# A change to a kernel

A Trainium2 kernel in raw Bass. Each change is traced through the code before it is run; then its result is given, and at the end why.

## The inputs

The reference program's inputs, by name, type and shape:

~~~text
x: float32 [2, 1024, 256]
ctx_1024: float32 [2, 64, 256]
mask_BxSxS2_ik1: int32 [2, 1024, 64]
L0_xattn_Wq: float32 [256, 256]
L0_xattn_bq: float32 [256]
L0_xattn_Wk: float32 [256, 256]
L0_xattn_bk: float32 [256]
L0_xattn_Wv: float32 [256, 256]
L0_xattn_bv: float32 [256]
L0_xattn_Wo: float32 [256, 256]
L0_xattn_bo: float32 [256]
L0_ffn_P_w: float32 [64, 256]
L0_ffn_U1: float32 [12, 64]
L0_ffn_U2: float32 [12, 64]
L0_ffn_U3: float32 [12, 64]
L0_ffn_W1: float32 [12, 256, 256]
L0_ffn_W2: float32 [12, 256, 256]
L0_ffn_b2: float32 [12, 256]
~~~

## The kernel

This version passes the check below. Parts that the changes do not touch are left out, as marked.

~~~python
from contextlib import ExitStack
import concourse.bass as bass
from concourse import mybir
ALU = mybir.AluOpType
ACT = mybir.ActivationFunctionType
AX_X = mybir.AxisListType.X
F32 = mybir.dt.float32
F32R = mybir.dt.float32r
BF16 = mybir.dt.bfloat16
I32 = mybir.dt.int32
U32 = mybir.dt.uint32
P = 128
MASKED = -2.0 ** 99
LN_EPS = 1e-5
EULER = 2.718281828459045
TOP_K = 3
def xattn_ffn_kernel(nc: bass.Bass, x, mask, ctx_t, wq_t, bq, wk_t, bk, wv_t, bv, wo_t, bo,
                     p_w, u_t, w1_t, w2_t, b2, out):
    BATCH, SEQ, D = x.shape
    KEYS = mask.shape[2]
    HEADS = 16
    DK = D // HEADS
    C = D // P
    TPB = SEQ // P
    T = BATCH * TPB
    EXPERTS = w1_t.shape[1]
    PAIRS = EXPERTS // 2
    ROUTES = 3 * EXPERTS
    HPC = P // DK
    HP = HEADS // 2
    VW = DK + 1
    CHUNKS = 2 * PAIRS
    RING = 3
    SCALE = float(DK) ** -0.5
    assert 2 * KEYS == P and C == 2 and EXPERTS % 2 == 0 and CHUNKS == T - 4
    def later(t, n):
        return not isinstance(t, int) or t >= n
    def slot1(t):
        return 0 if isinstance(t, int) and t == 0 else 2 * t - 1
    def slot2(t):
        return 2 * T - 1 if isinstance(t, int) and t == T - 1 else 2 * t + 2
    HPG = HPC // 2
    HALF = P // 2
    KBD = 7
    V_SET = KBD + 2 * BATCH
    SETUP = V_SET + 2
    ROW = 32
    SUMS = EXPERTS + 1
    BANK = (0, 1, 2, 3, 4, 6)
    ROUTE_Z, ROUTE_TOP, ROUTE_EXP, ROUTE_INDEX, ROUTE_STEPS = 1, 4, 5, 8, 14
    with ExitStack() as ctx:
        def sb(name, shape, dt=F32):
            return ctx.enter_context(nc.sbuf_tensor(name, shape, dt))
        def sem(name):
            return ctx.enter_context(nc.semaphore(name))
        x_all = sb("x_all", [P, T, D])
# ... lines 57 to 69 left out
        stage = sb("stage", [P, RING, C, 2 * D])
# ... lines 71 to 75 left out
        minus_half = sb("minus_half", [P, 1])
        eps = sb("eps", [P, 1])
# ... lines 78 to 87 left out
        kbd_l = sb("kbd_l", [P, BATCH, C, HPC, KEYS], F32R)
        v_ext = sb("v_ext", [P, BATCH, HP, 2 * VW])
        wo_h = sb("wo_h", [P, C, D], F32R)
        wo_l = sb("wo_l", [P, C, D], F32R)
        router_w = sb("router_w", [P, C, ROUTES])
        b2_hhl = sb("b2_hhl", [3 * ROW, D], F32R)
        w_h = sb("w_h", [P, CHUNKS, C, 2 * D], F32R)
        w_l = sb("w_l", [P, CHUNKS, C, 2 * D], F32R)
        bn = sb("bn", [P, 6])
        mean_var = sb("mean_var", [P, 2])
        var_eps = sb("var_eps", [P, 1])
        rstd = sb("rstd", [P, 1])
        xn = sb("xn", [P, D])
        xn_t = sb("xn_t", [P, C, P])
        q = sb("q", [P, C, P])
        q_hl = sb("q_hl", [P, C, 2, P], F32R)
        q_h = sb("q_h", [P, C, P], F32R)
        s_d = sb("s_d", [P, HEADS, KEYS])
        s_max = sb("s_max", [P, HEADS])
        prob = sb("prob", [P, HEADS, KEYS])
        prob_t = sb("prob_t", [P, HP, P])
        r_sum = sb("r_sum", [P, HEADS])
        a_n = sb("a_n", [P, D])
        a_h = sb("a_h", [P, C, P], F32R)
        a_l = sb("a_l", [P, C, P], F32R)
        xf = sb("xf", [P, D])
        xf_t = sb("xf_t", [P, C, P])
        xf_h = sb("xf_h", [P, C, P], F32R)
        xf_l = sb("xf_l", [P, C, P], F32R)
# ... lines 117 to 136 left out
        banks = ctx.enter_context(nc.psum_tensor("banks", [P, 8, 512], F32))
# ... lines 138 to 146 left out
        ps_t = banks[:, 5, 0:D].rearrange("p (c t) -> p c t", c=C)
# ... lines 148 to 150 left out
        def place_high_keys(engine, b, signal):
            engine.tensor_tensor(kbd_hh[:, b, :, :, :, :].rearrange("p c g h k -> p (c g) h k"),
                                 kt_hh[:, :, :, b * KEYS:(b + 1) * KEYS].rearrange("p c g k -> p (c g) k").unsqueeze(2)
                                 .to_broadcast([P, 2 * C, HPG, KEYS]),
                                 head_in[:, :].unsqueeze(1).unsqueeze(3).to_broadcast([P, 2 * C, HPG, KEYS]),
                                 ALU.mult).then_inc(signal, 1)
        def place_low_keys(engine, b, signal):
            engine.tensor_tensor(kbd_l[:, b, :, :, :],
                                 kt_l[:, :, b * KEYS:(b + 1) * KEYS].unsqueeze(2).to_broadcast([P, C, HPC, KEYS]),
                                 head_of[:, :].unsqueeze(1).unsqueeze(3).to_broadcast([P, C, HPC, KEYS]),
                                 ALU.mult).then_inc(signal, 1)
        def mask_keys(engine, b, signal):
            engine.wait_ge(mask_in[b], 16)
            engine.tensor_scalar(mask_bias[:, b * TPB:(b + 1) * TPB, :], mask_all[:, b * TPB:(b + 1) * TPB, :],
                                 0, MASKED, ALU.is_equal, ALU.mult).then_inc(signal, 1)
        def is_last(t):
            return isinstance(t, int) and t == T - 1
        def h_buffers(t):
            return (xf_h, xf_l) if is_last(t) else (h_h, h_l)
        def weights2(t):
            return c_new if is_last(t) else c_cur
# ... lines 172 to 184 left out
        w_split = sem("w_split")
        bn_done, stats_ready = sem("bn_done"), sem("stats_ready")
        var_ready, rstd_ready = sem("var_ready"), sem("rstd_ready")
        xn_ready = sem("xn_ready")
        xb_ready = sem("xb_ready")
        xt_done, xt_copied = sem("xt_done"), sem("xt_copied")
# ... lines 191 to 202 left out
        bn2_done, stats2_ready = sem("bn2_done"), sem("stats2_ready")
        var2_ready, rstd2_ready = sem("var2_ready"), sem("rstd2_ready")
        xf_ready, xft_done = sem("xf_ready"), sem("xft_done")
        xf_copied, xf_hi, xf_lo = sem("xf_copied"), sem("xf_hi"), sem("xf_lo")
# ... lines 207 to 225 left out
        def _(sp):
            sp.dma_start(x_all[:, 0:1, :], x_dram[0][:, 0:1, :]).then_inc(x_in[0], 16)
            sp.dma_start(wk_sb[:, :, :], rows(wk_t)).then_inc(k_in, 16)
            sp.dma_start(wq_sb[:, :, :], rows(wq_t)).then_inc(q_in, 16)
            sp.dma_start(x_all[:, 1:2, :], x_dram[0][:, 1:2, :]).then_inc(x_in[1], 16)
            sp.dma_start(mask_all[:, 0:TPB, :], mask_dram[0]).then_inc(mask_in[0], 16)
            sp.dma_start(wv_sb[:, :, :], rows(wv_t)).then_inc(v_in, 16)
            sp.dma_start(bv_sb[:, :], bv.partition_broadcast(P)).then_inc(bv_in, 16)
            sp.dma_start(bo_sb[:, :], bo.partition_broadcast(P)).then_inc(bo_in, 16)
            sp.dma_start(x_all[:, 2:TPB, :], x_dram[0][:, 2:TPB, :]).then_inc(x_in[2], 16)
            sp.dma_start(wo_sb[:, :, :], rows(wo_t)).then_inc(o_in, 16)
            sp.dma_start(pw_sb[:, :], p_w).then_inc(ffn_in, 16)
            sp.dma_start(u_sb[:, :], u_t).then_inc(ffn_in, 16)
            for i in range(3):
                sp.dma_start(b2_sb[i * ROW:i * ROW + EXPERTS, :], b2).then_inc(ffn_in, 16)
            sp.dma_start(mask_all[:, TPB:T, :], mask_dram[1]).then_inc(mask_in[1], 16)
            sp.dma_start(x_all[:, TPB:T, :], x_dram[1]).then_inc(x_in[3], 16)
            for n in range(CHUNKS):
                layer, pair = n // PAIRS, n % PAIRS
                if n >= RING:
                    sp.wait_ge(w_split, n - RING + 1)
                sp.dma_start(stage[:, n % RING, :, :],
                             w_dram[layer][:, :, pair * 2 * D:(pair + 1) * 2 * D]).then_inc(w_in[n % RING], 16)
            def store(b, j, sums):
                sp.wait_ge(acc, sums)
                sp.dma_start(out_dram[:, b, j, :], x_all[:, j + b * TPB, :]).then_inc(stored, 16)
            for b in range(BATCH):
                with sp.Fori(0, TPB if b < BATCH - 1 else TPB - 1) as j:
                    store(b, j, 2 * SUMS * j + (2 * SUMS * b * TPB + 3 * SUMS))
            store(BATCH - 1, TPB - 1, 2 * SUMS * T)
            sp.wait_ge(stored, 16 * T)
        @block.gpsimd
        def _(pool):
            pool.memset(ident[:, :], 0.0).then_inc(consts_set, 1)
            pool.memset(ones[:, :], 1.0).then_inc(consts_set, 1)
            pool.memset(head_of[:, :], 1.0).then_inc(consts_set, 1)
            pool.memset(minus_half[:, :], -0.5).then_inc(consts_set, 1)
            pool.memset(eps[:, :], LN_EPS).then_inc(consts_set, 1)
            pool.memset(euler[:, :], EULER).then_inc(consts_set, 1)
            pool.iota(iota_e[:, :], pattern=[[1, EXPERTS]], base=0, channel_multiplier=0,
# ... lines 266 to 271 left out
            pool.wait_ge(consts_set, 9)
            pool.affine_select(out=head_of[:, :], in_=head_of[:, :], compare_op=ALU.is_ge, fill=0.0, base=DK - 1,
                               pattern=[[DK, HPC]], channel_multiplier=-1).then_inc(consts_set, 1)
            pool.wait_ge(consts_set, 10)
            pool.tensor_tensor(head_in[:, :], head_of[:, 0:HPG], head_of[:, HPG:HPC], ALU.add).then_inc(consts_set, 1)
            pool.memset(b2_hhl[:, :].bitcast(F32), 0.0).then_inc(consts_set, 1)
            pool.memset(c3_hlh[:, :, :], 0.0).then_inc(consts_set, 1)
            pool.memset(v_ext[:, :, :, :], 0.0).then_inc(consts_set, 1)
            pool.wait_ge(consts_set, 14)
            for side in range(2):
                pool.memset(v_ext[side * KEYS:(side + 1) * KEYS, :, :, side * VW + DK], 1.0).then_inc(consts_set, 1)
            pool.wait_ge(consts_set, 16)
            def inverse_deviation(t, stats, var, out_sem):
                pool.wait_ge(stats, t + 1)
                pool.tensor_tensor(var_eps[:, :], mean_var[:, 1:2], eps[:, :], ALU.add).then_inc(var, 1)
                pool.wait_ge(var, t + 1)
                pool.tensor_tensor(rstd[:, :], var_eps[:, :], minus_half[:, :], ALU.pow).then_inc(out_sem, 1)
            def add_output_bias(t):
                pool.wait_ge(xn_ready, t + 1)
                pool.tensor_tensor(x_all[:, t, :], x_all[:, t, :], bo_sb[:, :], ALU.add).then_inc(xb_ready, 1)
            def split_weights(n, slot):
                pool.wait_ge(w_hi, n + 1)
                pool.tensor_tensor(w_l[:, n, :, :], stage[:, slot, :, :], w_h[:, n, :, :].bitcast(F32),
                                   ALU.subtract).then_inc(w_split, 1)
            def attention(t):
                inverse_deviation(t, stats_ready, var_ready, rstd_ready)
                add_output_bias(t - 1)
            inverse_deviation(0, stats_ready, var_ready, rstd_ready)
            inverse_deviation(1, stats_ready, var_ready, rstd_ready)
            pool.wait_ge(setup_dve, 5)
            place_low_keys(pool, 0, kbd_set)
            inverse_deviation(2, stats_ready, var_ready, rstd_ready)
            pool.wait_ge(bo_in, 16)
            add_output_bias(0)
            add_output_bias(1)
            place_low_keys(pool, 1, kbd_set)
            attention(3)
            pool.wait_ge(kt_hh_set, 4)
            place_high_keys(pool, 1, kbd_set)
            pool.wait_ge(wo_hi, 1)
            pool.tensor_tensor(wo_l[:, :, :], wo_sb[:, :, :], wo_h[:, :, :].bitcast(F32),
                               ALU.subtract).then_inc(wo_lo, 1)
            attention(4)
            mask_keys(pool, 1, mask_set)
            with pool.Fori(0, CHUNKS // RING - 1) as g:
                for r in range(RING):
                    attention(g * RING + (r + 5))
                    split_weights(g * RING + r, r)
            for n in range(CHUNKS - RING, CHUNKS):
                if n < CHUNKS - 1:
                    attention(n + 5)
                else:
                    add_output_bias(T - 1)
                    inverse_deviation(0, stats2_ready, var2_ready, rstd2_ready)
                split_weights(n, n % RING)
            def exponentials(t):
                pool.wait_ge(route, ROUTE_STEPS * t + ROUTE_EXP)
                pool.tensor_tensor(top_e[:, :], euler[:, :], top_d[:, :, :].rearrange("p r k -> p (r k)"),
                                   ALU.pow).then_inc(e_ready, 1)
            def split_c3(t):
                if is_last(t):
                    pool.wait_ge(route, ROUTE_STEPS * T)
                else:
                    pool.wait_ge(c_moved, t + 1)
                if later(t, 1):
                    pool.wait_ge(c3t_done, t)
                pool.tensor_tensor(c3_hlh[:, 0:3:2, 0:EXPERTS].bitcast(F32R),
                                   weights2(t)[:, 2:3, :].to_broadcast([P, 2, EXPERTS]),
                                   ones[:, 0:2 * EXPERTS].rearrange("p (k e) -> p k e", k=2),
                                   ALU.mult).then_inc(c3_hi, 1)
                pool.wait_ge(c3_hi, t + 1)
                pool.tensor_tensor(c3_hlh[:, 1, 0:EXPERTS], weights2(t)[:, 2, :], c3_hlh[:, 0, 0:EXPERTS],
                                   ALU.subtract).then_inc(c3_lo, 1)
            exponentials(0)
            inverse_deviation(1, stats2_ready, var2_ready, rstd2_ready)
            exponentials(1)
            split_c3(0)
            with pool.Fori(2, T) as t:
                inverse_deviation(t, stats2_ready, var2_ready, rstd2_ready)
                exponentials(t)
                split_c3(t - 1)
            split_c3(T - 1)
        @block.scalar
        def _(act):
            act.dma_start(ctx_sb[:, :, :], rows(ctx_t)).then_inc(ctx_in, 16)
            act.dma_start(bk_sb[:, :], bk).then_inc(ctx_in, 16)
            act.dma_start(bq_sb[:, :], bq).then_inc(bq_in, 16)
            def copy_xt(t):
                act.wait_ge(xt_done, t + 1)
                if later(t, 1):
                    act.wait_ge(q_done, t)
                nc.scalar.activation(xn_t[:, :, :], ps_x, ACT.Copy).then_inc(xt_copied, 1)
            def q_high(t):
                act.wait_ge(q_done, t + 1)
# ... lines 366 to 374 left out
                for group in range(2):
                    r = slice(group * HALF, (group + 1) * HALF)
                    nc.scalar.activation(q_hl[r, :, group, :], q[r, :, :], ACT.Copy).then_inc(q_hi, 1)
                nc.scalar.activation(q_h[:, :, :], q[:, :, :], ACT.Copy).then_inc(q_full, 1)
            def exp_scores(t):
                act.wait_ge(s_ready, t + 1)
                if later(t, 1):
                    act.wait_ge(pt_done, 2 * t)
                nc.scalar.activation(prob[:, :, :], s_d[:, :, :], ACT.Exp).then_inc(p_ready, 1)
            def copy_pt(t):
                if later(t, 1):
                    act.wait_ge(pv_done, t)
                for half in range(2):
                    act.wait_ge(pt_done, 2 * t + half + 1)
                    j = half * HP // 2
                    nc.scalar.activation(prob_t[:, j:j + HP // 2, :], ps_pt[:, j:j + HP // 2, :],
                                         ACT.Copy).then_inc(pt_copied, 1)
            def a_high(t):
                act.wait_ge(at_done, t + 1)
                if later(t, 1):
                    act.wait_ge(o_done, t)
                nc.scalar.activation(a_h[:, :, :], ps_a, ACT.Copy).then_inc(a_hi, 1)
            def copy_xf(t):
                act.wait_ge(xft_done, t + 1)
                if later(t, 1):
                    act.wait_ge(z_done, t)
                    act.wait_ge(xf_lo, t)
                nc.scalar.activation(xf_t[:, :, :], ps_t, ACT.Copy).then_inc(xf_copied, 1)
                act.wait_ge(xf_copied, t + 1)
                nc.scalar.activation(xf_h[:, :, :], xf_t[:, :, :], ACT.Copy).then_inc(xf_hi, 1)
            act.wait_ge(consts_set, 8)
            nc.scalar.activation(ident_b[:, :], ident[:, :], ACT.Copy).then_inc(ident_b_set, 1)
            copy_xt(0)
            act.wait_ge(setup_dve, 3)
            for group in range(2):
                for half in range(2):
                    nc.scalar.activation(kt_hh[half * HALF:(half + 1) * HALF, :, group, :].bitcast(F32R),
                                         kt[group * HALF:(group + 1) * HALF, :, :], ACT.Copy).then_inc(kt_hh_set, 1)
            act.wait_ge(bq_in, 16)
            q_high(0)
            copy_xt(1)
            q_high(1)
            exp_scores(0)
            copy_xt(2)
            act.wait_ge(o_in, 16)
            nc.scalar.activation(wo_h[:, :, :], wo_sb[:, :, :], ACT.Copy).then_inc(wo_hi, 1)
            act.wait_ge(ffn_in, 80)
            act.wait_ge(consts_set, 12)
            for i in range(3):
                r = slice(i * ROW, i * ROW + EXPERTS)
                nc.scalar.activation(b2_hhl[r, :], b2_sb[r, :], ACT.Copy).then_inc(b2_hi, 1)
            copy_pt(0)
            q_high(2)
            exp_scores(1)
            copy_xt(3)
            def attention(t):
                copy_pt(t)
                a_high(t - 1)
                q_high(t + 2)
                exp_scores(t + 1)
            def split_weights(g, r):
                act.wait_ge(w_in[r], g * 16 + 16)
                nc.scalar.activation(w_h[:, g * RING + r, :, :], stage[:, r, :, :], ACT.Copy).then_inc(w_hi, 1)
            attention(1)
            copy_xt(4)
# ... lines 440 to 457 left out
            def h_high(t):
                act.wait_ge(ht_done, t + 1)
                nc.scalar.activation(h_buffers(t)[0][:, :, :], ps_t, ACT.Copy).then_inc(h_hi, 1)
            def copy_c3t(t):
                act.wait_ge(c3t_done, t + 1)
                nc.scalar.activation(c3_t[:, :], ps_c3, ACT.Copy).then_inc(c3t_copied, 1)
            def gelu(t, acc_count):
                act.wait_ge(acc, acc_count)
                if later(t, 1):
                    act.wait_ge(ht_done, t)
                nc.scalar.activation(h[:, :], h_in[:, :], ACT.Gelu).then_inc(h_ready, 1)
            gelu(0, SUMS)
            def experts(t):
                h_high(t)
                copy_c3t(t)
                gelu(t + 1, SUMS * 2 * (t + 1))
                copy_xf(t + 2)
            experts(0)
            with act.Fori(1, T - 2) as t:
                experts(t)
            h_high(T - 2)
            copy_c3t(T - 2)
            gelu(T - 1, SUMS * 2 * (T - 1))
            h_high(T - 1)
            copy_c3t(T - 1)
        @block.vector
        def _(dve):
            def statistics(t, src, done, ready):
                dve.bn_stats(bn[:, :], src[:, t, :]).then_inc(done, 1)
                dve.wait_ge(done, t + 1)
                dve.memset(waited[:, :], 0.0)
                dve.bn_aggr(mean_var[:, :], bn[:, :]).then_inc(ready, 1)
            def normalise(t, src, dst, rstd_sem, ready):
                dve.wait_ge(rstd_sem, t + 1)
                dve.tensor_scalar(dst[:, :], src[:, t, :], mean_var[:, 0:1], rstd[:, 0:1],
                                  ALU.subtract, ALU.mult).then_inc(ready, 1)
            def stats1(t):
                statistics(t, x_all, bn_done, stats_ready)
            def normalise1(t):
                if later(t, 1):
                    dve.wait_ge(xt_done, t)
                normalise(t, x_all, xn, rstd_ready, xn_ready)
            def normalise2(t):
                dve.wait_ge(xft_done, t)
                normalise(t, x_all, xf, rstd2_ready, xf_ready)
            def q_low(t):
                dve.wait_ge(q_hi, 2 * t + 2)
                if later(t, 1):
                    dve.wait_ge(s_done, t)
                for group in range(2):
                    r = slice(group * HALF, (group + 1) * HALF)
                    other = slice((1 - group) * HALF, (2 - group) * HALF)
                    ins = dve.tensor_tensor(q_hl[other, :, group, :], q[r, :, :], q_hl[r, :, group, :].bitcast(F32),
                                            ALU.subtract)
                ins.then_inc(q_ready, 1)
            def max_scores(t):
                dve.wait_ge(s_done, t + 1)
                dve.tensor_reduce(s_max[:, :], ps_s, AX_X, ALU.max).then_inc(s_maxed, 1)
            def subtract_max(t):
                if later(t, 1):
                    dve.wait_ge(p_ready, t)
                dve.wait_ge(s_maxed, t + 1)
                dve.tensor_tensor(s_d[:, :, :], ps_s, s_max[:, :].unsqueeze(2).to_broadcast([P, HEADS, KEYS]),
                                  ALU.subtract).then_inc(s_ready, 1)
            def divide_by_sum(t):
                dve.wait_ge(pv_done, t + 1)
                pv = ps_v.rearrange("p (h v) -> p h v", v=VW)
                dve.reciprocal(r_sum[:, :], pv[:, :, DK]).then_inc(sum_rec, 1)
                dve.wait_ge(sum_rec, t + 1)
                if later(t, 1):
                    dve.wait_ge(at_done, t)
                dve.tensor_tensor(a_n[:, :].rearrange("p (h v) -> p h v", v=DK), pv[:, :, 0:DK],
                                  r_sum[:, :].unsqueeze(2).to_broadcast([P, HEADS, DK]),
                                  ALU.mult).then_inc(a_ready, 1)
            def a_low(t):
                dve.wait_ge(a_hi, t + 1)
                if later(t, 1):
                    dve.wait_ge(o_done, t)
                dve.tensor_tensor(a_l[:, :, :], ps_a, a_h[:, :, :].bitcast(F32), ALU.subtract).then_inc(a_lo, 1)
            def add_attention(t):
                dve.wait_ge(o_done, t + 1)
                dve.wait_ge(xb_ready, t + 1)
                o = ps_o_last if is_last(t) else ps_o
                dve.tensor_tensor(x_all[:, t, :], o, x_all[:, t, :], ALU.add).then_inc(x2_ready, 1)
            dve.wait_ge(x_in[0], 16)
            stats1(0)
# ... lines 544 to 551 left out
            for c in range(C):
                dve.tensor_scalar(kt[:, c, :], banks[:, 0, c * P:(c + 1) * P], bk_sb[:, c:c + 1], SCALE,
                                  ALU.add, ALU.mult).then_inc(setup_dve, 1)
            dve.wait_ge(setup_dve, 3)
            dve.tensor_copy(kt_h[:, :, :].bitcast(F32R), kt[:, :, :]).then_inc(setup_dve, 1)
            dve.wait_ge(setup_dve, 4)
            dve.tensor_tensor(kt_l[:, :, :], kt[:, :, :], kt_h[:, :, :], ALU.subtract).then_inc(setup_dve, 1)
            normalise1(1)
            dve.wait_ge(consts_set, 11)
# ... lines 561 to 566 left out
            def add_value_bias(b):
                dve.wait_ge(v_done, b + 1)
                for side in range(2):
                    r = slice(side * KEYS, (side + 1) * KEYS)
                    v = banks[r, 2 + b, 0:D].rearrange("p (j s v) -> p j s v", s=2, v=DK)[:, :, side, :]
                    bias = bv_sb[r, :].rearrange("p (j s v) -> p j s v", s=2, v=DK)[:, :, side, :]
                    dve.tensor_tensor(v_ext[r, b, :, side * VW:side * VW + DK], v, bias,
                                      ALU.add).then_inc(setup_dve, 1)
            dve.wait_ge(consts_set, 16)
            dve.wait_ge(bv_in, 16)
# ... lines 577 to 593 left out
            dve.tensor_tensor(b2_hhl[r, :], b2_sb[r, :], b2_hhl[r, :].bitcast(F32),
                              ALU.subtract).then_inc(setup_dve, 1)
            def attention(t):
                max_scores(t + 1)
                subtract_max(t + 1)
                a_low(t - 1)
                normalise1(t + 3)
                q_low(t + 2)
                divide_by_sum(t)
                add_attention(t - 1)
            attention(1)
            stats1(5)
            dve.wait_ge(x_in[3], 16)
            with dve.Fori(2, T - 4) as t:
                attention(t)
                stats1(t + 4)
            attention(T - 4)
            statistics(0, x_all, bn2_done, stats2_ready)
            def xf_low(t):
                dve.wait_ge(xf_hi, t + 1)
                dve.tensor_tensor(xf_l[:, :, :], xf_t[:, :, :], xf_h[:, :, :].bitcast(F32), ALU.subtract).then_inc(xf_lo, 1)
            def h_low(t):
                dve.wait_ge(h_hi, t + 1)
                high, low = h_buffers(t)
                dve.tensor_tensor(low[:, :, :], ps_t, high[:, :, :].bitcast(F32), ALU.subtract).then_inc(h_lo, 1)
            def find_top(t):
                n = ROUTE_STEPS * t
                dve.wait_ge(z_done, t + 1)
                dve.tensor_copy(z_sb[:, :, :].rearrange("p r e -> p (r e)"), ps_z).then_inc(route, 1)
                dve.wait_ge(route, n + ROUTE_Z)
                dve.memset(waited[:, :], 0.0)
                for r in range(3):
                    dve.max(top[:, r, :], z_sb[:, r, :]).then_inc(route, 1)
# ... lines 627 to 629 left out
                dve.tensor_tensor(top_d[:, :, :], top[:, :, 0:TOP_K],
                                  top[:, :, 0:1].to_broadcast([P, 3, TOP_K]), ALU.subtract).then_inc(route, 1)
                for r in range(3):
                    dve.max_index(top_i[:, r, :], top[:, r, :], z_sb[:, r, :]).then_inc(route, 1)
            def combine_weights(t):
                n = ROUTE_STEPS * t + ROUTE_INDEX
                dve.wait_ge(route, n)
                dve.tensor_tensor(at_e[:, :, :, :],
                                  top_i[:, :, 0:TOP_K].unsqueeze(2).to_broadcast([P, 3, EXPERTS, TOP_K]),
                                  iota_e[:, :].unsqueeze(1).unsqueeze(3).to_broadcast([P, 3, EXPERTS, TOP_K]),
                                  ALU.is_equal).then_inc(route, 1)
                dve.wait_ge(e_ready, t + 1)
                e = top_e[:, :].rearrange("p (r k) -> p r k", r=3)
                dve.tensor_reduce(e_sum[:, :], e, AX_X, ALU.add).then_inc(route, 1)
                dve.wait_ge(route, n + 2)
                dve.reciprocal(e_rec[:, :], e_sum[:, :]).then_inc(route, 1)
                dve.wait_ge(route, n + 3)
                dve.tensor_tensor(top_w[:, :, :], e, e_rec[:, :].unsqueeze(2).to_broadcast([P, 3, TOP_K]),
                                  ALU.mult).then_inc(route, 1)
                dve.wait_ge(route, n + 4)
                dve.tensor_tensor(w_at_e[:, :, :, :], at_e[:, :, :, :],
                                  top_w[:, :, :].unsqueeze(2).to_broadcast([P, 3, EXPERTS, TOP_K]),
                                  ALU.mult).then_inc(route, 1)
                dve.wait_ge(route, n + 5)
                if later(t, 1):
                    dve.wait_ge(c_moved, t)
                dve.tensor_reduce(c_new[:, :, :], w_at_e[:, :, :, :], AX_X, ALU.add).then_inc(route, 1)
            def move_weights(t):
                dve.wait_ge(route, ROUTE_STEPS * (t + 1))
                if later(t, 1):
                    dve.wait_ge(c3t_done, t)
                    dve.wait_ge(acc, SUMS * (2 * t + 1))
                dve.tensor_copy(c_cur[:, :, :], c_new[:, :, :]).then_inc(c_moved, 1)
            def sum_pair(slot, pair, weights, sums, added):
                dve.wait_ge(pair_done, PAIRS * slot + pair + 1)
                for e in (2 * pair, 2 * pair + 1):
                    product = banks[:, BANK[pair], (e % 2) * D:(e % 2 + 1) * D]
                    if pair == 0 and e >= added:
                        dve.tensor_scalar(sums[e % 2][:, :], product, weights[:, e:e + 1], None,
                                          ALU.mult).then_inc(acc, 1)
                        continue
                    if pair > 0:
                        dve.wait_ge(acc, SUMS * slot + e - 1)
                    dve.scalar_tensor_tensor(out=sums[e % 2][:, :], in0=product, scalar=weights[:, e:e + 1],
                                             in1=sums[e % 2][:, :], op0=ALU.mult, op1=ALU.add).then_inc(acc, 1)
            def last_sum(slot, sums, dst):
                dve.wait_ge(acc, SUMS * slot + EXPERTS)
                dve.tensor_tensor(dst, sums[0][:, :], sums[1][:, :], ALU.add).then_inc(acc, 1)
            def layer1_pairs(t, pairs, last=True):
                for pair in pairs:
                    if pair == 0:
                        dve.wait_ge(route, ROUTE_STEPS * (t + 1))
                    if pair == 0 and later(t, 1):
                        dve.wait_ge(h_ready, t)
                    sum_pair(slot1(t), pair, c_new[:, 0, :], sum1, 0)
                    if pair == PAIRS - 1 and last:
                        last_sum(slot1(t), sum1, h_in[:, :])
            def start_layer2(t):
                dve.wait_ge(y_done, t + 1)
                if is_last(t):
                    dve.wait_ge(acc, SUMS * slot2(t))
                dve.tensor_tensor(sum2[0][:, :], ps_y, x_all[:, t, :], ALU.add).then_inc(y_added, 1)
                dve.wait_ge(y_added, t + 1)
                if not is_last(t):
                    dve.wait_ge(c_moved, t + 1)
            def layer2_pairs(t, pairs):
                for pair in pairs:
                    sum_pair(slot2(t), pair, weights2(t)[:, 1, :], sum2, 1)
                    if pair == PAIRS - 1:
                        last_sum(slot2(t), sum2, x_all[:, t, :])
            max_scores(T - 2)
            subtract_max(T - 2)
            a_low(T - 4)
            normalise(0, x_all, xf, rstd2_ready, xf_ready)
            q_low(T - 1)
            divide_by_sum(T - 3)
            add_attention(T - 4)
            statistics(1, x_all, bn2_done, stats2_ready)
            xf_low(0)
            max_scores(T - 1)
            subtract_max(T - 1)
            a_low(T - 3)
            find_top(0)
            divide_by_sum(T - 2)
            add_attention(T - 3)
            combine_weights(0)
            normalise2(1)
            layer1_pairs(0, range(0, 2))
            a_low(T - 2)
            divide_by_sum(T - 1)
            add_attention(T - 2)
            layer1_pairs(0, range(2, 3))
            a_low(T - 1)
            layer1_pairs(0, range(3, PAIRS), last=False)
            add_attention(T - 1)
            xf_low(1)
            last_sum(0, sum1, h_in[:, :])
            find_top(1)
            move_weights(0)
            combine_weights(1)
            def experts(t, ahead=True):
                if ahead:
                    statistics(t + 2, x_all, bn2_done, stats2_ready)
                layer1_pairs(t + 1, range(0, 3))
                h_low(t)
                if ahead:
                    normalise2(t + 2)
                layer1_pairs(t + 1, range(3, PAIRS))
                start_layer2(t)
                layer2_pairs(t, range(0, 1))
                if ahead:
                    xf_low(t + 2)
                layer2_pairs(t, range(1, 4))
                if ahead:
                    find_top(t + 2)
                else:
                    h_low(t + 1)
                layer2_pairs(t, range(4, PAIRS))
                if ahead:
                    move_weights(t + 1)
                    combine_weights(t + 2)
# ... lines 751 to 757 left out
        def _(pe):
            def split_product(dst, left, right):
                (lh, ll), (rh, rl) = left, right
                terms = [(c, a, b) for c in range(C) for a, b in ((lh, rh), (ll, rh), (lh, rl))]
                for i, (c, a, b) in enumerate(terms):
                    ins = pe.matmul(dst, a(c), b(c), start=(i == 0), stop=(i == len(terms) - 1))
                return ins
            def whole(w):
                return lambda c: w[:, c, :]
            def keys_project(m):
                for c in range(C):
                    ins = pe.matmul(banks[:, 0, m * P:(m + 1) * P], wk_sb[:, c, m * P:(m + 1) * P],
                                    ctx_sb[:, c, :], start=(c == 0), stop=(c == C - 1))
                ins.then_inc(kt_done, 1)
            def values_project(b):
                pe.wait_ge(v_in, 16)
                pe.wait_ge(setup_dve, 1)
                for c in range(C):
                    ins = pe.matmul(banks[:, 2 + b, 0:D], ctx_dup[:, c, b, :, :].rearrange("p s k -> p (s k)"),
                                    wv_sb[:, c, :], start=(c == 0), stop=(c == C - 1))
                ins.then_inc(v_done, 1)
            def router_weights():
                pe.wait_ge(ffn_in, 80)
                for c in range(C):
                    ins = pe.matmul(ps_g[:, c, :], pw_sb[:, c * P:(c + 1) * P],
                                    u_sb[:, :], start=True, stop=True)
                ins.then_inc(g_done, 1)
            def transpose_x(t):
                pe.wait_ge(xn_ready, t + 1)
                if later(t, 1):
                    pe.wait_ge(xt_copied, t)
                for c in range(C):
                    ins = pe.transpose(ps_x[:, c, :], xn[:, c * P:(c + 1) * P], ident[:, :])
                ins.then_inc(xt_done, 1)
            def queries(t):
                pe.wait_ge(xt_copied, t + 1)
                if later(t, 1):
                    pe.wait_ge(q_copied, C * t)
                for m in range(C):
                    for c in range(C):
                        ins = pe.matmul(ps_q[:, m, :], wq_sb[:, c, m * P:(m + 1) * P], xn_t[:, c, :],
                                        start=(c == 0), stop=(c == C - 1))
                ins.then_inc(q_done, 1)
            def scores(t, b):
                pe.wait_ge(q_ready, t + 1)
# ... lines 803 to 805 left out
                for c in range(C):
# ... lines 807 to 811 left out
                    ins = pe.matmul(banks[:, c, :], q_h[:, c, :], kbd_l[:, b, c, :, :].rearrange("p h k -> p (h k)"),
                                    start=False, stop=True)
                ins.then_inc(s_done, 1)
            def transpose_probs(t):
                pe.wait_ge(p_ready, t + 1)
                if later(t, 1):
                    pe.wait_ge(pt_copied, 2 * t)
                for half in range(2):
                    for j in range(half * HP // 2, (half + 1) * HP // 2):
                        ins = pe.transpose(ps_pt[:, j, :], prob[:, 2 * j:2 * j + 2, :].rearrange("p h k -> p (h k)"),
                                           ident[:, :])
                    ins.then_inc(pt_done, 1)
            def weigh_values(t, b):
                if later(t, 1):
                    pe.wait_ge(a_ready, t)
                for half in range(2):
                    pe.wait_ge(pt_copied, 2 * t + half + 1)
                    for j in range(half * HP // 2, (half + 1) * HP // 2):
                        ins = pe.matmul(ps_v[:, j * 2 * VW:(j + 1) * 2 * VW], prob_t[:, j, :], v_ext[:, b, j, :],
                                        start=True, stop=True)
                ins.then_inc(pv_done, 1)
            def transpose_a(t):
                pe.wait_ge(a_ready, t + 1)
                if later(t, 1):
                    pe.wait_ge(x2_ready, t)
                else:
                    pe.wait_ge(setup_dve, V_SET + 1)
                for c in range(C):
                    ins = pe.transpose(ps_a[:, c, :], a_n[:, c * P:(c + 1) * P], ident[:, :])
                ins.then_inc(at_done, 1)
            def output_project(t):
                if isinstance(t, int) and t == 0:
                    pe.wait_ge(wo_lo, 1)
                pe.wait_ge(a_lo, t + 1)
                o = ps_o_last if is_last(t) else ps_o
                split_product(o, (whole(a_h), whole(a_l)), (whole(wo_h), whole(wo_l))).then_inc(o_done, 1)
            def transpose_xf(t):
                pe.wait_ge(xf_ready, t + 1)
                if later(t, 2):
                    pe.wait_ge(h_lo, t - 1)
                else:
                    pe.wait_ge(xf_copied if t else xt_copied, 1 if t else T)
                for c in range(C):
                    ins = pe.transpose(ps_t[:, c, :], xf[:, c * P:(c + 1) * P], ident[:, :])
                ins.then_inc(xft_done, 1)
            def logits(t):
                pe.wait_ge(xf_copied, t + 1)
                if later(t, 2):
                    pe.wait_ge(y_added, t - 1)
                elif t == 1:
                    pe.wait_ge(x2_ready, T)
                for c in range(C):
                    ins = pe.matmul(ps_z, xf_t[:, c, :], router_w[:, c, :], start=(c == 0), stop=(c == C - 1))
                ins.then_inc(z_done, 1)
            def transpose_h(t):
                pe.wait_ge(h_ready, t + 1)
                n = min(t + 2, T) if isinstance(t, int) else t + 2
                pe.wait_ge(xf_copied, n)
                for c in range(C):
                    ins = pe.transpose(ps_t[:, c, :], h[:, c * P:(c + 1) * P], ident[:, :])
                ins.then_inc(ht_done, 1)
            def transpose_c3(t):
                pe.wait_ge(c3_lo, t + 1)
                if later(t, 1):
                    pe.wait_ge(y_added, t)
                pe.transpose(ps_c3, c3_hlh[:, :, :].rearrange("p k r -> p (k r)"), ident[:, :]).then_inc(c3t_done, 1)
            def expert_bias(t):
                pe.wait_ge(c3t_copied, t + 1)
                pe.matmul(ps_y, c3_t[:, :], b2_hhl[:, :], start=True, stop=True).then_inc(y_done, 1)
            def expert_pairs(slot, pairs, left, layer):
                for pair in pairs:
                    if later(slot, 1):
                        pe.wait_ge(acc, SUMS * slot - SUMS + 2 * pair + 2)
                    n = layer * PAIRS + pair
                    split_product(banks[:, BANK[pair], :], left,
                                  (lambda c: w_h[:, n, c, :], lambda c: w_l[:, n, c, :])).then_inc(pair_done, 1)
            xf_parts, h_parts = (whole(xf_h), whole(xf_l)), (whole(h_h), whole(h_l))
            pe.wait_ge(k_in, 16)
# ... lines 890 to 912 left out
            def attention(t, b, b_next):
                scores(t + 1, b_next)
                transpose_probs(t)
                transpose_a(t - 1)
                queries(t + 2)
                weigh_values(t, b)
                output_project(t - 1)
# ... lines 920 to 934 left out
            output_project(T - 3)
            pe.wait_ge(w_split, PAIRS)
            pe.wait_ge(s_ready, T)
            pe.wait_ge(xf_lo, 1)
# ... lines 939 to 952 left out
            def experts(t, ahead=True):
                pe.wait_ge(xf_lo, t + 2)
                expert_pairs(slot1(t + 1), range(0, 3), xf_parts, 0)
                transpose_h(t)
                transpose_c3(t)
                expert_pairs(slot1(t + 1), range(3, PAIRS), xf_parts, 0)
                expert_bias(t)
                pe.wait_ge(h_lo, t + 1)
                if ahead:
                    transpose_xf(t + 2)
                expert_pairs(slot2(t), range(0, 3), h_parts, 1)
                if ahead:
                    logits(t + 2)
                else:
                    transpose_h(t + 1)
                    transpose_c3(t + 1)
                expert_pairs(slot2(t), range(3, PAIRS), h_parts, 1)
# ... lines 970 to 976 left out
_INS = ["x", "mask", "ctx_t", "wq_t", "bq", "wk_t", "bk", "wv_t", "bv", "wo_t", "bo", "p_w", "u_t", "w1_t", "w2_t", "b2"]
_OUTS = [((2, 1024, 256), "float32")]
def kernel(x, ctx_1024, mask_BxSxS2_ik1, L0_xattn_Wq, L0_xattn_bq, L0_xattn_Wk, L0_xattn_bk, L0_xattn_Wv,
# ... lines 980 to 1001 left out
    for name in _INS:
        a = _np.ascontiguousarray(laid_out[name])
        arrays[f"in_{name}_dram"] = a
        args.append(nc.dram_tensor(f"in_{name}_dram", a.shape, _mybir.dt.from_np(a.dtype), kind="ExternalInput").ap())
    for i, (shape, dtype) in enumerate(_OUTS):
        dt = _mybir.dt.from_np(_np.dtype(dtype))
        args.append(nc.dram_tensor(f"out_{i}_dram", shape, dt, kind="ExternalOutput").ap())
# ... lines 1009 to 1012 left out
~~~

## The check

Each version is built for the chip and then run in the instruction-level simulator with its race detector on. The run must end, and the outputs must be finite and agree with the reference within bounds. A version can fail by a data race, a semaphore race, a deadlock, NaN or inf, wrong values, a read of memory that it has not written, or a refusal by the build. The simulator fills memory that was never written with NaN and refuses most reads of bytes that still belong to an earlier tile.

## Change 1, to the kernel above

~~~diff
--- before.py
+++ after.py
@@ -97,6 +97,10 @@
         mean_var = sb("mean_var", [P, 2])
         var_eps = sb("var_eps", [P, 1])
         rstd = sb("rstd", [P, 1])
+        bn2 = sb("bn2", [P, 6])
+        mean_var2 = sb("mean_var2", [P, 2])
+        var_eps2 = sb("var_eps2", [P, 1])
+        rstd2 = sb("rstd2", [P, 1])
         xn = sb("xn", [P, D])
         xn_t = sb("xn_t", [P, C, P])
         q = sb("q", [P, C, P])
@@ -281,26 +285,33 @@
             for side in range(2):
                 pool.memset(v_ext[side * KEYS:(side + 1) * KEYS, :, :, side * VW + DK], 1.0).then_inc(consts_set, 1)
             pool.wait_ge(consts_set, 16)
-            def inverse_deviation(t, stats, var, out_sem):
-                pool.wait_ge(stats, t + 1)
-                pool.tensor_tensor(var_eps[:, :], mean_var[:, 1:2], eps[:, :], ALU.add).then_inc(var, 1)
-                pool.wait_ge(var, t + 1)
-                pool.tensor_tensor(rstd[:, :], var_eps[:, :], minus_half[:, :], ALU.pow).then_inc(out_sem, 1)
+            def inverse_deviation(t):
+                pool.wait_ge(stats_ready, t + 1)
+                pool.tensor_tensor(var_eps[:, :], mean_var[:, 1:2], eps[:, :], ALU.add).then_inc(var_ready, 1)
+                pool.wait_ge(var_ready, t + 1)
+                pool.tensor_tensor(rstd[:, :], var_eps[:, :], minus_half[:, :], ALU.pow).then_inc(rstd_ready, 1)
+            def inverse_deviation2(t):
+                pool.wait_ge(stats2_ready, t + 1)
+                pool.tensor_tensor(var_eps2[:, :], mean_var2[:, 1:2], eps[:, :], ALU.add).then_inc(var2_ready, 1)
+                pool.wait_ge(var2_ready, t + 1)
+                pool.tensor_tensor(rstd2[:, :], var_eps2[:, :], minus_half[:, :], ALU.pow).then_inc(rstd2_ready, 1)
             def add_output_bias(t):
                 pool.wait_ge(xn_ready, t + 1)
                 pool.tensor_tensor(x_all[:, t, :], x_all[:, t, :], bo_sb[:, :], ALU.add).then_inc(xb_ready, 1)
             def split_weights(n, slot):
                 pool.wait_ge(w_hi, n + 1)
-                pool.tensor_tensor(w_l[:, n, :, :], stage[:, slot, :, :], w_h[:, n, :, :].bitcast(F32),
-                                   ALU.subtract).then_inc(w_split, 1)
+                for c in range(C):
+                    ins = pool.tensor_tensor(w_l[:, n, c, :], stage[:, slot, c, :], w_h[:, n, c, :].bitcast(F32),
+                                             ALU.subtract)
+                ins.then_inc(w_split, 1)
             def attention(t):
-                inverse_deviation(t, stats_ready, var_ready, rstd_ready)
+                inverse_deviation(t)
                 add_output_bias(t - 1)
-            inverse_deviation(0, stats_ready, var_ready, rstd_ready)
-            inverse_deviation(1, stats_ready, var_ready, rstd_ready)
+            inverse_deviation(0)
+            inverse_deviation(1)
             pool.wait_ge(setup_dve, 5)
             place_low_keys(pool, 0, kbd_set)
-            inverse_deviation(2, stats_ready, var_ready, rstd_ready)
+            inverse_deviation(2)
             pool.wait_ge(bo_in, 16)
             add_output_bias(0)
             add_output_bias(1)
@@ -322,7 +333,8 @@
                     attention(n + 5)
                 else:
                     add_output_bias(T - 1)
-                    inverse_deviation(0, stats2_ready, var2_ready, rstd2_ready)
+                if n == CHUNKS - 2:
+                    inverse_deviation2(0)
                 split_weights(n, n % RING)
             def exponentials(t):
                 pool.wait_ge(route, ROUTE_STEPS * t + ROUTE_EXP)
@@ -343,11 +355,11 @@
                 pool.tensor_tensor(c3_hlh[:, 1, 0:EXPERTS], weights2(t)[:, 2, :], c3_hlh[:, 0, 0:EXPERTS],
                                    ALU.subtract).then_inc(c3_lo, 1)
             exponentials(0)
-            inverse_deviation(1, stats2_ready, var2_ready, rstd2_ready)
+            inverse_deviation2(1)
             exponentials(1)
             split_c3(0)
             with pool.Fori(2, T) as t:
-                inverse_deviation(t, stats2_ready, var2_ready, rstd2_ready)
+                inverse_deviation2(t)
                 exponentials(t)
                 split_c3(t - 1)
             split_c3(T - 1)
@@ -396,12 +408,10 @@
                 nc.scalar.activation(a_h[:, :, :], ps_a, ACT.Copy).then_inc(a_hi, 1)
             def copy_xf(t):
                 act.wait_ge(xft_done, t + 1)
+                nc.scalar.activation(xf_h[:, :, :], ps_t, ACT.Copy).then_inc(xf_hi, 1)
                 if later(t, 1):
                     act.wait_ge(z_done, t)
-                    act.wait_ge(xf_lo, t)
                 nc.scalar.activation(xf_t[:, :, :], ps_t, ACT.Copy).then_inc(xf_copied, 1)
-                act.wait_ge(xf_copied, t + 1)
-                nc.scalar.activation(xf_h[:, :, :], xf_t[:, :, :], ACT.Copy).then_inc(xf_hi, 1)
             act.wait_ge(consts_set, 8)
             nc.scalar.activation(ident_b[:, :], ident[:, :], ACT.Copy).then_inc(ident_b_set, 1)
             copy_xt(0)
@@ -482,24 +492,27 @@
             copy_c3t(T - 1)
         @block.vector
         def _(dve):
-            def statistics(t, src, done, ready):
-                dve.bn_stats(bn[:, :], src[:, t, :]).then_inc(done, 1)
+            def statistics(t, parts, dst, done, ready):
+                dve.bn_stats(parts[:, :], x_all[:, t, :]).then_inc(done, 1)
                 dve.wait_ge(done, t + 1)
                 dve.memset(waited[:, :], 0.0)
-                dve.bn_aggr(mean_var[:, :], bn[:, :]).then_inc(ready, 1)
-            def normalise(t, src, dst, rstd_sem, ready):
-                dve.wait_ge(rstd_sem, t + 1)
-                dve.tensor_scalar(dst[:, :], src[:, t, :], mean_var[:, 0:1], rstd[:, 0:1],
-                                  ALU.subtract, ALU.mult).then_inc(ready, 1)
+                dve.bn_aggr(dst[:, :], parts[:, :]).then_inc(ready, 1)
             def stats1(t):
-                statistics(t, x_all, bn_done, stats_ready)
+                statistics(t, bn, mean_var, bn_done, stats_ready)
+            def stats2(t):
+                statistics(t, bn2, mean_var2, bn2_done, stats2_ready)
             def normalise1(t):
                 if later(t, 1):
                     dve.wait_ge(xt_done, t)
-                normalise(t, x_all, xn, rstd_ready, xn_ready)
+                dve.wait_ge(rstd_ready, t + 1)
+                dve.tensor_scalar(xn[:, :], x_all[:, t, :], mean_var[:, 0:1], rstd[:, 0:1],
+                                  ALU.subtract, ALU.mult).then_inc(xn_ready, 1)
             def normalise2(t):
-                dve.wait_ge(xft_done, t)
-                normalise(t, x_all, xf, rstd2_ready, xf_ready)
+                if later(t, 1):
+                    dve.wait_ge(xft_done, t)
+                dve.wait_ge(rstd2_ready, t + 1)
+                dve.tensor_scalar(xf[:, :], x_all[:, t, :], mean_var2[:, 0:1], rstd2[:, 0:1],
+                                  ALU.subtract, ALU.mult).then_inc(xf_ready, 1)
             def q_low(t):
                 dve.wait_ge(q_hi, 2 * t + 2)
                 if later(t, 1):
@@ -607,11 +620,12 @@
             with dve.Fori(2, T - 4) as t:
                 attention(t)
                 stats1(t + 4)
+            stats2(0)
             attention(T - 4)
-            statistics(0, x_all, bn2_done, stats2_ready)
+            normalise2(0)
             def xf_low(t):
                 dve.wait_ge(xf_hi, t + 1)
-                dve.tensor_tensor(xf_l[:, :, :], xf_t[:, :, :], xf_h[:, :, :].bitcast(F32), ALU.subtract).then_inc(xf_lo, 1)
+                dve.tensor_tensor(xf_l[:, :, :], ps_t, xf_h[:, :, :].bitcast(F32), ALU.subtract).then_inc(xf_lo, 1)
             def h_low(t):
                 dve.wait_ge(h_hi, t + 1)
                 high, low = h_buffers(t)
@@ -700,12 +714,11 @@
             max_scores(T - 2)
             subtract_max(T - 2)
             a_low(T - 4)
-            normalise(0, x_all, xf, rstd2_ready, xf_ready)
             q_low(T - 1)
             divide_by_sum(T - 3)
             add_attention(T - 4)
-            statistics(1, x_all, bn2_done, stats2_ready)
             xf_low(0)
+            stats2(1)
             max_scores(T - 1)
             subtract_max(T - 1)
             a_low(T - 3)
@@ -729,7 +742,7 @@
             combine_weights(1)
             def experts(t, ahead=True):
                 if ahead:
-                    statistics(t + 2, x_all, bn2_done, stats2_ready)
+                    stats2(t + 2)
                 layer1_pairs(t + 1, range(0, 3))
                 h_low(t)
                 if ahead:
@@ -849,8 +862,11 @@
                 pe.wait_ge(xf_ready, t + 1)
                 if later(t, 2):
                     pe.wait_ge(h_lo, t - 1)
+                elif t == 1:
+                    pe.wait_ge(xf_copied, 1)
+                    pe.wait_ge(xf_lo, 1)
                 else:
-                    pe.wait_ge(xf_copied if t else xt_copied, 1 if t else T)
+                    pe.wait_ge(xt_copied, T)
                 for c in range(C):
                     ins = pe.transpose(ps_t[:, c, :], xf[:, c * P:(c + 1) * P], ident[:, :])
                 ins.then_inc(xft_done, 1)
@@ -867,6 +883,7 @@
                 pe.wait_ge(h_ready, t + 1)
                 n = min(t + 2, T) if isinstance(t, int) else t + 2
                 pe.wait_ge(xf_copied, n)
+                pe.wait_ge(xf_lo, n)
                 for c in range(C):
                     ins = pe.transpose(ps_t[:, c, :], h[:, c * P:(c + 1) * P], ident[:, :])
                 ins.then_inc(ht_done, 1)
~~~

### Trace

**Step 1. Hunks in order.**
- Buffers: adds `bn2`, `mean_var2`, `var_eps2`, `rstd2`; 56 bytes per partition.
- Pool: `inverse_deviation(t)` keeps the old buffers; `inverse_deviation2(t)` uses the new ones with `stats2_ready`, `var2_ready`, `rstd2_ready`.
- Pool `split_weights`: one subtraction per `c`, with `w_split` on the second.
- Pool tail: `inverse_deviation2(0)` moves from n=11 to n=10; later calls are renamed.
- ACT `copy_xf`: `xf_h` now comes from `ps_t`, before `z_done`; the waits on `xf_lo` and `xf_copied` go; `xf_t` is copied second.
- DVE: `stats1`/`stats2`, `normalise1`/`normalise2`; `stats2(0)` before `attention(T - 4)`, `normalise2(0)` after it; `stats2(1)` after `xf_low(0)`; `xf_low` reads `ps_t`.
- PE: `transpose_xf(1)` and `transpose_h` gain waits on `xf_lo`.

**Step 2. Constants.** D=256, C=2, TPB=8, T=16. `CHUNKS == T - 4` gives 12, PAIRS=6, EXPERTS=12, SUMS=13. `ps_t = banks[:, 5, 0:D]` lies in bank 5, all four quadrants.

**Step 3. Are the new statistics buffers written before they are read?** `stats2(0)` writes `bn2`, waits `bn2_done` 1, then writes `mean_var2` with `stats2_ready` 1. The pool writes `var_eps2`, waits `var2_ready` 1, then writes `rstd2`. `normalise2(0)` waits `rstd2_ready` 1. For t=1, `stats2(1)` follows `normalise2(0)` on DVE's strict FIFO, and the pool rewrites `rstd2` only after `stats2_ready` 2. In the middle, `experts(5)` runs `stats2(7)` after `normalise2(6)` of `experts(4)`. The last is `stats2(15)` in `experts(13)`, consumed by the pool loop's t=15. All bytes have a writer and an ordered reader.

**Step 4. Is `x_all[:, 0, :]` final when `stats2(0)` reads it?** `add_attention(0)` runs in DVE `attention(1)`, ten loop trips earlier, with many waits between. `add_attention(1)` likewise runs in `attention(2)`. Both reads are final.

**Step 5. Does the earlier pool wait make a cycle?** The pool loop covers n=0..8 with `attention(5)` to `attention(13)`. At n=10 the pool runs `attention(15)`, which needs `stats_ready` 16 (`stats1(15)`, DVE trip 11) and `xn_ready` 15 (`normalise1(14)`, same trip). It then needs `stats2_ready` 1, which DVE gives before `attention(12)`. `normalise1(15)` inside that call needs `rstd_ready` 16, already issued ahead of `inverse_deviation2(0)`. `normalise2(0)` needs the pool past `split_weights(9)`, hence `w_hi` 10. ACT's placement of that split is left out; ACT before its `exp_scores(14)` needs no DVE work beyond `attention(12)`. No printed line forms a cycle.

**Step 6. Is one increment enough for two pool subtractions?** The Trainium skill describes the pool as strict FIFO per Q7 core: each core finishes its partitions of one instruction before the next. The two write disjoint `c` ranges, and neither reads the other's output. The second's completion on all eight cores therefore covers the first. `sp.wait_ge(w_split, n - RING + 1)` still guards `stage`, and every `w_split` value is unchanged.

**Step 7. Can ACT overwrite `xf_h` early, with `z_done` and `xf_lo` gone?** For t≥2, `experts(t-2)` on PE issues all six pairs of `slot1(t-1)` before `transpose_xf(t)`, and matmuls complete in order, so `xft_done` t+1 covers them. `xf_low(t-1)` precedes `normalise2(t)` on DVE, which feeds `xf_ready`. For t=1, the PE placement is left out. `normalise2(1)` follows `find_top(0)`, which waits for `z_done` 1, so `transpose_xf(1)` must follow `logits(0)`. The old protection of slot 0's reads could thus come only from `xft_done` 2, which remains.

**Step 8. `xf_t` and `xf_l`.** `xf_t` is now read only by `logits`; `act.wait_ge(z_done, t)` covers its rewrite. `xf_l` is rewritten after `xf_hi`, itself after `xft_done`, hence after the matmuls of the previous trip. The removed `xf_lo` wait is not needed for SBUF bytes.

**Step 9. Can PE overwrite `ps_t` before `xf_low` reads it?** `transpose_xf(1)` waits for `xf_copied` 1 and `xf_lo` 1. `transpose_h(0)` waits for both at 2, and `transpose_h(15)` at n=16. `transpose_xf(2)` waits for `h_lo` 1, which follows `transpose_h(0)`. PE writes are ordered after both kinds of reader.

**Step 10. Are the two readers of bank 5 ordered with each other?** The first ACT copy reads `ps_t` and raises `xf_hi`. DVE runs `dve.wait_ge(xf_hi, t + 1)` and then reads `ps_t` in `tensor_tensor(xf_l..., ps_t, ...)`. ACT meanwhile continues to `activation(xf_t[:, :, :], ps_t, ACT.Copy)`. At t=0 it waits for nothing; at t=1 only for `z_done` 1; at t=8 only for `z_done` 8, already met; at t=15 for `z_done` 15. DVE does not wait for `xf_copied`, and ACT does not wait for `xf_lo` t+1. The second ACT read and the DVE read are unordered on every trip, in the same bank and all quadrants.

**Step 11. Does a read against a read count?** The Trainium skill's PSUM page says ScalarE and VectorE reads of one bank × quadrant at the same time raise `PSUM_COLLISION`, reads against reads included, and colliding readers mostly get wrong data. In the version before, `xf_h` and `xf_low` both read SBUF `xf_t`, so bank 5 had one reader per `transpose_xf`. The split of `h` differs: `h_high(t)` is ACT's only read of `ps_t`, and the next ACT read of it waits for `xft_done`, which follows `h_lo`. No such line orders the new pair.

**Step 12. Operands.** `xf_low` takes one PSUM and one SBUF input, which DVE allows; `xf_h` from `ps_t` is a legal ACT read. The split values are unchanged because `xf_t` is a plain copy.

**Step 13. Weighing.** Buffers, SBUF reuse, PE overwrites and semaphore counts close. The fault that stands is the ACT copy into `xf_t` against the DVE subtraction, both reading bank 5 with nothing between them from t=0 on. The forecast is a PSUM bank conflict. The remaining doubt is whether the detector holds two reads against each other; if it does not, the version would pass.

Verdict before the run: it fails with a data race (chance of passing: 36 in 100).

### Result

The version failed with a data race.

~~~text
PsumBankConflict: PSUM bank conflict (core 0): DVE READ(banks) and the earlier Activation READ(banks) both use PSUM bank 5, partitions 0-31, and nothing orders them: the earlier instruction is Activation instruction #178 and engine DVE is only synchronized with Activation instructions through #177.
Prior Instruction I-708 : ACT Activation out=[dt.float32@xf_t_set:[[256, 128], [1, 256]]] in=[dt.float32@banks_set+2560:[[4096, 128], [1, 256]], 0, 1, 0] func=ActivationFunctionType.Copy  update:S[xf_copied]++1
Current Instruction I-1016 : DVE TensorTensor wait:S[xf_hi]>=1 out=[dt.float32r@xf_l_set:[[256, 128], [1, 256]]] in=[dt.float32@banks_set+2560:[[4096, 128], [1, 256]], dt.float32@xf_h_set:[[256, 128], [1, 256]]] op=AluOpType.subtract  update:S[xf_lo]++1
~~~

## Trying a fix

Step 10 found this fault. ACT I-708, #178, is the `xf_t` copy that raises `xf_copied`. DVE I-1016 waits only for `xf_hi` 1, which is #177, the `xf_h` copy; both then read bank 5. `xf_low` must also wait for `xf_copied`.

~~~diff
--- before.py
+++ after.py
@@ -626,4 +626,5 @@
             def xf_low(t):
                 dve.wait_ge(xf_hi, t + 1)
+                dve.wait_ge(xf_copied, t + 1)
                 dve.tensor_tensor(xf_l[:, :, :], ps_t, xf_h[:, :, :].bitcast(F32), ALU.subtract).then_inc(xf_lo, 1)
             def h_low(t):
~~~

Both ACT reads now end before DVE reads `ps_t`, and PE rewrites it only after `xf_lo`. No cycle is added: `xf_copied` t+1 needs `z_done` t, which `find_top(t - 1)` already awaited on DVE. No count changes. The risk is a hidden second fault: `logits` waits for `xf_copied` but not `xf_lo`, which would matter if the left-out `ps_z` lay in bank 5. Its `y_added` wait makes another bank likely. Chance of passing: 87 in 100.

The patched version passed the check.

The run confirms that the added `xf_copied` wait cures the reported conflict; it was not run on a chip. The subtraction gives up starting before `xf_t` is copied. An ACT wait for `xf_lo` t+1 before that copy would be another place, untested. The forecast's bank for `ps_z` was a guess at a left-out line. The pool's split subtraction was not tested alone.

## Why change 1 failed

Before the change, `xf_low` read SBUF `xf_t` and not bank 5, so it could not meet an ACT read of that bank. The rule that two engines' reads of one bank must be ordered comes from the message and from the Trainium skill's PSUM page. By that page, reads that overlap on a chip raise `PSUM_COLLISION` and colliding readers mostly get wrong data. That overlap on a chip is not run.

The trace in hindsight. The forecast before the run of change 1 was right; step 11 gave the rule.

Step 1 is false: "56 bytes per partition" should be 40, from (6 + 2 + 1 + 1) × 4.

Step 11 is false at the end: "the next ACT read of it waits for `xft_done`" does not hold after `h_high(T - 2)`. The next is `h_high(T - 1)`, which waits for `ht_done` 16; in the printed PE `experts`, `transpose_h(t + 1)` follows the `h_lo` wait, so the conclusion stands.

Step 10's "on every trip" is unproven at t=1: `xf_low(1)` follows `add_attention(T - 1)`, and where ACT places `copy_xf(1)` is left out. The message shows t=0. Steps 5 and 7 also lean on left-out placements.

The failing result settles step 13's doubt: the detector does hold two reads against each other. The patched version's pass reveals no second fault behind the first.

To carry over. When a second operation is made to read PSUM directly instead of an SBUF copy, check that its read is ordered, before or after, with every access by another engine to the same bank and 32-partition quadrant, reads included, and not just with the instruction that produced its operand.
